# A change to a kernel

A Trainium2 kernel in Tile for eight cores. Each change is traced through the code before it is run; then its result is given, and at the end why.

## The inputs

From the reference program:

~~~python
kernel_name = 'mk_adj_ffn_d1_adj_r2_82391d'
~~~

The reference program's inputs, by name, type and shape, before any split over the cores:

~~~text
x: bfloat16 [3327, 256]
adj: bfloat16 [3327, 3327]
L0_gnn_weight: bfloat16 [256, 256]
L0_gnn_bias: bfloat16 [256]
L0_ffn_gate_w: bfloat16 [8, 256]
L0_ffn_w1: bfloat16 [8, 768, 256]
L0_ffn_w3: bfloat16 [8, 768, 256]
L0_ffn_w2: bfloat16 [8, 256, 768]
L0_ffn_sw1: bfloat16 [1536, 256]
L0_ffn_sw3: bfloat16 [1536, 256]
L0_ffn_sw2: bfloat16 [256, 1536]
~~~

## The kernel

This version passes the check below. Lines that stand in the diff are not repeated here, as marked.

~~~python
import contextlib
from concourse import bass, mybir
BF = mybir.dt.bfloat16
F32 = mybir.dt.float32
# ... lines 5 to 16 stand in the diff
def input_shard_spec():
    ex = (("core_a", "core_b", "hbm"), None, None)
    return {
        "L0_ffn_w1": ex,
        "L0_ffn_w3": ex,
        "L0_ffn_w2": ex,
        "L0_ffn_sw1": (("core_b", "hbm"), "core_a"),
        "L0_ffn_sw3": (("core_b", "hbm"), "core_a"),
        "L0_ffn_sw2": ("core_a", ("core_b", "hbm")),
    }
def kernel(tc, ins, outs):
# ... lines 28 to 39 stand in the diff
        w3r = gk.tile([128, 6, D], BF, name="w3r")
        w2r = gk.tile([128, 2, 768], BF, name="w2r")
        s1r = gk.tile([128, 3, 128], BF, name="s1r")
        s3r = gk.tile([128, 3, 128], BF, name="s3r")
        s2r = gk.tile([128, 384], BF, name="s2r")
        xo = wk.tile([TP, NJ, D], BF, name="xo")
# ... lines 46 to 69 stand in the diff
        ident = cst.tile([128, 128], BF, name="ident")
        nc.gpsimd.memset(ident[:], 1.0)
        nc.gpsimd.affine_select(out=ident[:], in_=ident[:], compare_op=OP.is_equal, fill=0.0, base=0, pattern=[[-1, 128]], channel_multiplier=1)
        ones = cst.tile([TP, TP], BF, name="ones")
# ... lines 74 to 280 stand in the diff
        ws = wk.tile([128, E, 2], F32, name="ws")
        nc.vector.tensor_copy(ws[:], wps[:])
# ... lines 283 to 321 stand in the diff
            z = 1 if j == 0 else 0
            nc.scalar.dma_start(out=out[b + z:b + TP, :], in_=every[z:TP, j, 7, :])
~~~

## The check

Each version is built for the chip and then run in the instruction-level simulator with its race detector on. The run must end, and the outputs must be finite and agree with the reference within bounds. A version can fail by a data race, a semaphore race, a deadlock, NaN or inf, wrong values, a read of memory that it has not written, or a refusal by the build. The simulator fills memory that was never written with NaN and refuses most reads of bytes that still belong to an earlier tile. Tile gives a tile its slot at its first write; tiles of one tag take their slots in the order in which the code first writes them, while other ready work may be reordered; a deadlock over slots is found when the kernel is built. The race detector takes semaphore waits and drains, with what follows from them, as order. Queue order serves between TensorE's matmuls and transposes, except in the row-tile case below; on another engine it does not order a compute instruction's write after an earlier compute instruction's read, whatever the distance. It also counts as data races, when nothing orders them, two engines on one PSUM bank and 32-partition quadrant, reads included; two matmuls from different row tiles of one tiling mode into one bank and quadrant; and two Pool instructions in which different Q7 cores both read or both write the same 16 partitions, the cores being counted from each operand's start partition. A wait on an engine's compute instruction covers its earlier compute instructions. Most reads of SBUF or PSUM bytes last written under another tensor's name are refused, padding included.

## Change 1, to the kernel above

~~~diff
--- before.py
+++ after.py
@@ -5,12 +5,14 @@
 ACT = mybir.ActivationFunctionType
 OP = mybir.AluOpType
 AX = mybir.AxisListType
+ENG = mybir.EngineType
 N = 3327
 D = 256
 NT = 26
 ROWS = 416
 TP = 104
 NJ = 4
+HR = 208
 E = 8
 CAP = 128
 EPS = 1e-5
@@ -28,12 +30,15 @@
     nc = tc.nc
     groups = [list(range(8))]
     x, adj, out = ins["x"], ins["adj"], outs[0]
-    with contextlib.ExitStack() as st_, contextlib.ExitStack() as st_g:
+    with contextlib.ExitStack() as st_, contextlib.ExitStack() as st_g, contextlib.ExitStack() as st_c:
         cst = st_.enter_context(tc.sbuf_pool(name="const", bufs=1))
         wp = st_.enter_context(tc.sbuf_pool(name="wts", bufs=1))
         wk = st_.enter_context(tc.sbuf_pool(name="work", bufs=1))
         pp = st_.enter_context(tc.psum_pool(name="ps", bufs=1))
         gk = st_g.enter_context(tc.sbuf_pool(name="gnn", bufs=1))
+        st_.enter_context(tc.manual_schedule())
+        def bank(shape, dt=F32, nm="ps"):
+            return pp.tile(shape, dt, name=nm, tag="ps", bufs=6)
         xt = gk.tile([128, NT, D], BF, name="xt")
         an = gk.tile([TP, NJ, N], BF, name="an")
         w1r = gk.tile([128, 6, D], BF, name="w1r")
@@ -46,24 +51,27 @@
         gw = cst.tile([E, D], BF, name="gw")
         wg = cst.tile([128, 2, D], BF, name="wg")
         bg = cst.tile([1, D], BF, name="bg")
-        for a, b in [(0, 4), (4, 8), (8, 14), (14, 20), (20, 25)]:
-            nc.scalar.dma_start(out=xt[:, a:b, :], in_=x[a * 128:b * 128, :].rearrange("(t p) d -> p t d", p=128))
+        ln_chunks = [(0, 3), (3, 8), (8, 14), (14, 20), (20, 24), (24, 26)]
+        for a, b in ln_chunks:
+            f = min(b, 25)
+            nc.scalar.dma_start(out=xt[:, a:f, :], in_=x[a * 128:f * 128, :].rearrange("(t p) d -> p t d", p=128))
         nc.scalar.dma_start(out=xt[:127, 25, :], in_=x[25 * 128:N, :])
         pid = nc.sync.partition_id()
         start = nc.s_assert_within(pid * ROWS - pid // 7, 0, N - ROWS, skip_runtime_bounds_check_because="the core index is in range(8)")
         arows = adj[bass.ds(start, ROWS), :].rearrange("(j p) k -> p j k", p=TP)
         cols = [0, 1024, 2048, N]
-        for c in range(3):
-            nc.sync.dma_start(out=an[:, 0:2, cols[c]:cols[c + 1]], in_=arows[:, 0:2, cols[c]:cols[c + 1]])
+        def load_adj(h):
+            for c in range(3):
+                nc.sync.dma_start(out=an[:, 2 * h:2 * h + 2, cols[c]:cols[c + 1]], in_=arows[:, 2 * h:2 * h + 2, cols[c]:cols[c + 1]])
+        load_adj(0)
         nc.sync.dma_start(out=s1r[:], in_=ins["L0_ffn_sw1"].rearrange("(p j) d -> p j d", j=3))
         nc.sync.dma_start(out=s3r[:], in_=ins["L0_ffn_sw3"].rearrange("(p j) d -> p j d", j=3))
         nc.sync.dma_start(out=s2r[:], in_=ins["L0_ffn_sw2"][:, :])
-        for c in range(3):
-            nc.sync.dma_start(out=an[:, 2:4, cols[c]:cols[c + 1]], in_=arows[:, 2:4, cols[c]:cols[c + 1]])
+        nc.sync.dma_start(out=gw[:], in_=ins["L0_ffn_gate_w"][:, :])
+        load_adj(1)
         nc.sync.dma_start(out=wg[:], in_=ins["L0_gnn_weight"].rearrange("(k p) f -> p k f", p=128))
         nc.sync.dma_start(out=bg[:], in_=ins["L0_gnn_bias"][:].unsqueeze(0))
         nc.sync.dma_start(out=xo[:], in_=x[bass.ds(start, ROWS), :].rearrange("(j p) d -> p j d", p=TP))
-        nc.sync.dma_start(out=gw[:], in_=ins["L0_ffn_gate_w"][:, :])
         nc.sync.dma_start(out=w1r[:], in_=ins["L0_ffn_w1"].rearrange("o (p j) d -> p (o j) d", j=6))
         nc.sync.dma_start(out=w3r[:], in_=ins["L0_ffn_w3"].rearrange("o (p j) d -> p (o j) d", j=6))
         nc.sync.dma_start(out=w2r[:], in_=ins["L0_ffn_w2"].rearrange("o (k p) h -> p (o k) h", p=128))
@@ -74,207 +82,330 @@
         nc.gpsimd.memset(ones[:], 1.0)
         tri = cst.tile([TP, TP], BF, name="tri")
         nc.gpsimd.affine_select(out=tri[:], in_=ones[:], compare_op=OP.is_gt, fill=0.0, base=0, pattern=[[1, TP]], channel_multiplier=-1)
-        slot1 = cst.tile([TP, CAP], F32, name="slot1")
-        nc.gpsimd.iota(slot1[:], pattern=[[1, CAP]], base=1, channel_multiplier=0, allow_small_or_imprecise_dtypes=True)
         slotb = cst.tile([TP, CAP], BF, name="slotb")
-        nc.vector.tensor_copy(slotb[:], slot1[:])
+        nc.gpsimd.iota(slotb[:], pattern=[[1, CAP]], base=1, channel_multiplier=0, allow_small_or_imprecise_dtypes=True)
         io8 = cst.tile([TP, E], F32, name="io8")
         nc.gpsimd.iota(io8[:], pattern=[[1, E]], base=0, channel_multiplier=0, allow_small_or_imprecise_dtypes=True)
-        tki = cst.tile([128, ROWS], F32, name="tki")
-        nc.gpsimd.iota(tki[:], pattern=[[1, ROWS]], base=-2 * TP, channel_multiplier=0, allow_small_or_imprecise_dtypes=True)
         tkb = cst.tile([128, ROWS], BF, name="tkb")
-        nc.vector.tensor_copy(tkb[:], tki[:])
-        own = cst.tile([TP, NJ, E], F32, name="own")
-        nc.gpsimd.iota(own[:], pattern=[[TP, NJ], [0, E]], base=-2 * TP, channel_multiplier=1, allow_small_or_imprecise_dtypes=True)
+        nc.gpsimd.iota(tkb[:], pattern=[[1, ROWS]], base=-2 * TP, channel_multiplier=0, allow_small_or_imprecise_dtypes=True)
         wr = wk.tile([TP, NJ, E, 2], BF, name="wr")
-        nc.vector.tensor_copy(wr[:, :, :, 1], own[:])
-        stx = wk.tile([128, NT, 6], F32, name="stx")
-        nc.gpsimd.memset(stx[:, 25, :], 0.0)
+        nc.gpsimd.iota(wr[:, :, :, 1], pattern=[[TP, NJ], [0, E]], base=-2 * TP, channel_multiplier=1, allow_small_or_imprecise_dtypes=True)
         epsc = cst.tile([128, 1], F32, name="epsc")
         nc.vector.memset(epsc[:], EPS)
+        mvx = wk.tile([128, NT, 2], F32, name="mvx")
+        nc.vector.memset(mvx[:, 25, :], 1.0)
         swT = wp.tile([128, 9, 128], BF, name="swT")
-        exAT = wp.tile([128, 24, 128], BF, name="exAT")
-        exBT = wp.tile([128, 12, 128], BF, name="exBT")
+        exT = wp.tile([128, 36, 128], BF, name="exT")
         shw = wp.tile([128, 8, 9, 128], BF, name="shw")
-        exA = wp.tile([128, 8, 24, 128], BF, name="exA")
+        exA = [wp.tile([128, 8, 12, 128], BF, name=f"exA{i}") for i in range(2)]
         exB = wp.tile([128, 8, 12, 128], BF, name="exB")
-        cnt = [0]
-        def evac(o, i):
-            cnt[0] += 1
-            if cnt[0] % 2:
-                nc.vector.tensor_copy(o, i)
-            else:
-                nc.scalar.copy(o, i)
-        def transposes(dst, srcs):
-            for b0 in range(0, len(srcs), 8):
-                grp = srcs[b0:b0 + 8]
-                tp = pp.tile([128, 8, 128], BF, name="tp", tag="tp", bufs=2)
-                for i, s in enumerate(grp):
-                    nc.tensor.transpose(tp[:, i, :], s, ident[:])
-                evac(dst[:, b0:b0 + len(grp), :], tp[:, :len(grp), :])
-        gT = cst.tile([128, 2, E], BF, name="gT")
-        tp = pp.tile([128, 8, 128], BF, name="tp", tag="tp", bufs=2)
-        for k in range(2):
-            nc.tensor.transpose(tp[:, k, :E], gw[:, k * 128:(k + 1) * 128], ident[:E, :E])
-        nc.vector.tensor_copy(gT[:], tp[:, :2, :E])
+        cc = st_c.enter_context(tc.collective(replica_groups=groups, shared_outs=[shw[:], exA[0][:], exA[1][:], exB[:]], sems=4))
+        def exchange(i, dst, src):
+            inc = cc.remote_dma_broadcast_einops(
+                dst.rearrange("p r b f -> p r (b f)"), src.rearrange("p b f -> p (b f)"),
+                remote_sem=cc.sems[i], repeat="R p f -> S p R f")
+            cc.wait_inc(cc.sems[i], inc, acquire=[dst[:]])
+        stx = wk.tile([128, NT, 6], F32, name="stx")
         rsx = wk.tile([128, NT], F32, name="rsx")
         nbx = wk.tile([128, NT], F32, name="nbx")
-        tmp = wk.tile([128, 4, NT], F32, name="tmp")
         kp = [128] * 25 + [127]
-        apply_on = "pavpapvpappav"
-        for a, b in [(0, 4), (4, 8), (8, 14), (14, 20), (20, 26)]:
+        how = ["pap", "papap", "pappap", "pappav", "pavp", "va"]
+        def ln_stats(t):
+            nc.vector.bn_stats(stx[:kp[t], t, :], xt[:kp[t], t, :])
+            nc.vector.bn_aggr(mvx[:kp[t], t, :], stx[:kp[t], t, :])
+        def ln_sqrt(c):
+            a, b = ln_chunks[c]
+            nc.scalar.activation(rsx[:, a:b], mvx[:, a:b, 1], ACT.Sqrt, bias=epsc[:])
+        def ln_scale(c):
+            a, b = ln_chunks[c]
+            nc.vector.reciprocal(rsx[:, a:b], rsx[:, a:b])
+            nc.vector.scalar_tensor_tensor(nbx[:, a:b], mvx[:, a:b, 0], -1.0, rsx[:, a:b], OP.mult, OP.mult)
+        def ln_apply(c, which):
+            a, b = ln_chunks[c]
             for t in range(a, b):
-                nc.vector.bn_stats(stx[:kp[t], t, :], xt[:kp[t], t, :])
-            sm_, df, vv, sd = (tmp[:, i, a:b] for i in range(4))
-            nc.gpsimd.tensor_tensor(sm_, stx[:, a:b, 1], stx[:, a:b, 4], OP.add)
-            nc.gpsimd.tensor_tensor(df, stx[:, a:b, 1], stx[:, a:b, 4], OP.subtract)
-            nc.gpsimd.tensor_tensor(vv, stx[:, a:b, 2], stx[:, a:b, 5], OP.add)
-            nc.gpsimd.tensor_scalar(df, df, 8.0, None, OP.mult)
-            nc.gpsimd.tensor_tensor(df, df, df, OP.mult)
-            nc.gpsimd.tensor_tensor(vv, vv, df, OP.add)
-            nc.scalar.activation(sd, vv, ACT.Sqrt, bias=epsc[:], scale=1.0 / D)
-            nc.vector.reciprocal(rsx[:, a:b], sd)
-            nc.vector.scalar_tensor_tensor(nbx[:, a:b], sm_, -0.5, rsx[:, a:b], OP.mult, OP.mult)
-            for t in range(a, b):
+                w = how[c][t - a]
+                if w not in which:
+                    continue
                 p = kp[t]
                 v, r, n = xt[:p, t, :], rsx[:p, t:t + 1], nbx[:p, t:t + 1]
-                how = apply_on[t % 13]
-                if how == "p":
+                if w == "p":
                     nc.gpsimd.tensor_scalar(v, v, r, n, OP.mult, OP.add)
-                elif how == "a":
+                elif w == "a":
                     nc.scalar.activation(v, v, ACT.Identity, bias=n, scale=r)
                 else:
                     nc.vector.tensor_scalar(v, v, r, n, OP.mult, OP.add)
-        HR = 2 * TP
+        G = [list(range(g, min(g + 4, NT))) for g in range(0, NT, 4)]
+        zp = [pp.tile([128, 2, HR], F32, name=f"z{h}", tag="acc", bufs=2) for h in range(2)]
+        tps, aTs = {}, {}
+        def four(tp, n=4):
+            return tp.rearrange("p a b -> p (a b)")[:, :n * HR].rearrange("p (u i) -> p u i", u=n)
+        def T(h, g):
+            tps[h, g] = tv = four(bank([128, 8, 128], BF, "tp"))
+            for u, t in enumerate(G[g]):
+                for j in range(2):
+                    nc.tensor.transpose(tv[:kp[t], u, j * TP:(j + 1) * TP], an[:, 2 * h + j, t * 128:t * 128 + kp[t]], ident[:TP, :TP])
+        def V(h, g, cp=None):
+            cp = cp or nc.scalar.copy
+            tv = tps.pop((h, g))
+            aTs[h, g] = aT = gk.tile([128, 4, HR], BF, name="aT", tag="aT", bufs=8)
+            if G[g][-1] == 25:
+                cp(aT[:, 0, :], tv[:, 0, :])
+                cp(aT[:127, 1, :], tv[:127, 1, :])
+            else:
+                cp(aT[:], tv)
+        def Z(h, g):
+            aT = aTs.pop((h, g))
+            for u, t in enumerate(G[g]):
+                for k in range(2):
+                    nc.tensor.matmul(zp[h][:, k, :], lhsT=xt[:kp[t], t, k * 128:(k + 1) * 128], rhs=aT[:kp[t], u, :], start=(t == 0 and k == 0), stop=(t == NT - 1), skip_group_check=True)
+        def transposes(dst, srcs, cp):
+            tp = bank([128, 8, 128], BF, "tp")
+            for i, s in enumerate(srcs):
+                nc.tensor.transpose(tp[:, i, :], s, ident[:])
+            cp(dst, tp[:, :len(srcs), :])
         x1 = wk.tile([TP, NJ, D], F32, name="x1")
         x1n = wk.tile([TP, NJ, D], BF, name="x1n")
         xT = wk.tile([128, 2, ROWS], BF, name="xT")
         s2 = wk.tile([TP, NJ, 6], F32, name="s2")
         mv = wk.tile([TP, NJ, 2], F32, name="mv")
         rs = wk.tile([TP, NJ], F32, name="rs")
-        lps = pp.tile([128, 512], F32, name="lps", tag="h", bufs=4)
-        for h in range(2):
-            zp = pp.tile([128, 2, HR], F32, name=f"z{h}", tag="acc", bufs=2)
-            for g0 in range(0, NT, 4):
-                ts = list(range(g0, min(g0 + 4, NT)))
-                tp = pp.tile([128, 8, 128], BF, name="tp", tag="tp", bufs=2)
-                tv = tp.rearrange("p a b -> p (a b)")[:, :4 * HR].rearrange("p (u i) -> p u i", u=4)
-                aT = gk.tile([128, 4, HR], BF, name="aT", tag="aT", bufs=8)
-                for u, t in enumerate(ts):
-                    for j in range(2):
-                        nc.tensor.transpose(tv[:kp[t], u, j * TP:(j + 1) * TP], an[:, 2 * h + j, t * 128:t * 128 + kp[t]], ident[:TP, :TP])
-                if ts[-1] == 25:
-                    nc.scalar.copy(aT[:, 0, :], tv[:, 0, :])
-                    nc.scalar.copy(aT[:127, 1, :], tv[:127, 1, :])
-                elif h == 0 or g0 % 8 == 0:
-                    nc.scalar.copy(aT[:], tv)
-                else:
-                    nc.vector.tensor_copy(aT[:], tv)
-                for u, t in enumerate(ts):
-                    for k in range(2):
-                        nc.tensor.matmul(zp[:, k, :], lhsT=xt[:kp[t], t, k * 128:(k + 1) * 128], rhs=aT[:kp[t], u, :], start=(t == 0 and k == 0), stop=(t == NT - 1), skip_group_check=True)
-                if h == 0 and g0 == 20:
-                    transposes(swT, [s1r[:, j, :] for j in range(3)] + [s3r[:, j, :] for j in range(3)] + [s2r[:, j::3] for j in range(3)])
-            zT = wk.tile([128, 2, HR], BF, name="zT", tag="zT", bufs=2)
-            nc.vector.tensor_copy(zT[:, 0, :], zp[:, 0, :])
-            nc.scalar.copy(zT[:, 1, :], zp[:, 1, :])
-            gp = pp.tile([128, 2, D], F32, name="gp", tag="h", bufs=4)
+        lg = wk.tile([TP, NJ, E], F32, name="lg")
+        zTs, gps = {}, {}
+        def z_out(h):
+            zTs[h] = zT = wk.tile([128, 2, HR], BF, name="zT", tag="zT", bufs=2)
+            nc.vector.tensor_copy(zT[:, 0, :], zp[h][:, 0, :])
+            nc.scalar.copy(zT[:, 1, :], zp[h][:, 1, :])
+        def zw(h):
+            zT = zTs[h]
+            gps[h] = gp = bank([128, 2, D], F32, "gp")
             for u in range(2):
+                nc.tensor.matmul(gp[:TP, u, :], lhsT=ones[0:1, :], rhs=bg[:], start=True, stop=False)
                 for k in range(2):
-                    nc.tensor.matmul(gp[:TP, u, :], lhsT=zT[:, k, u * TP:(u + 1) * TP], rhs=wg[:, k, :], start=(k == 0), stop=False)
-                nc.tensor.matmul(gp[:TP, u, :], lhsT=ones[0:1, :], rhs=bg[:], start=False, stop=True)
-            js = slice(2 * h, 2 * h + 2)
+                    nc.tensor.matmul(gp[:TP, u, :], lhsT=zT[:, k, u * TP:(u + 1) * TP], rhs=wg[:, k, :], start=False, stop=(k == 1))
+        def x1_stats(h):
             for j in (2 * h, 2 * h + 1):
-                nc.vector.tensor_tensor(x1[:, j, :], gp[:TP, j - 2 * h, :], xo[:, j, :], OP.add)
+                nc.vector.tensor_tensor(x1[:, j, :], gps[h][:TP, j - 2 * h, :], xo[:, j, :], OP.add)
                 nc.vector.bn_stats(s2[:, j, :], x1[:, j, :])
                 nc.vector.bn_aggr(mv[:, j, :], s2[:, j, :])
+        def x1_norm(h):
+            js = slice(2 * h, 2 * h + 2)
             nc.scalar.activation(rs[:, js], mv[:, js, 1], ACT.Sqrt, bias=epsc[:TP, :])
             nc.vector.reciprocal(rs[:, js], rs[:, js])
             for j in (2 * h, 2 * h + 1):
                 nc.vector.tensor_scalar(x1n[:, j, :], x1[:, j, :], mv[:, j, 0:1], rs[:, j:j + 1], OP.subtract, OP.mult)
-            tp = pp.tile([128, 8, 128], BF, name="tp", tag="tp", bufs=2)
-            tv = tp.rearrange("p a b -> p (a b)")[:, :2 * HR].rearrange("p (u i) -> p u i", u=2)
+        def x1_T(h):
+            tv = four(bank([128, 8, 128], BF, "tp"), 2)
             for k in range(2):
                 for j in range(2):
                     nc.tensor.transpose(tv[:, k, j * TP:(j + 1) * TP], x1n[:, 2 * h + j, k * 128:(k + 1) * 128], ident[:TP, :TP])
             nc.vector.tensor_copy(xT[:, :, h * HR:(h + 1) * HR], tv)
+        def gate(h):
+            lps = bank([128, 512], F32, "lps")
             for j in (2 * h, 2 * h + 1):
                 for k in range(2):
                     nc.tensor.matmul(lps[:TP, j * E:(j + 1) * E], lhsT=xT[:, k, j * TP:(j + 1) * TP], rhs=gT[:, k, :], start=(k == 0), stop=(k == 1))
-        transposes(exAT, [w[:, j, k * 128:(k + 1) * 128] for w in (w1r, w3r) for j in range(6) for k in range(2)])
-        transposes(exBT, [w2r[:, k, j::6] for j in range(6) for k in range(2)])
-        with tc.collective(replica_groups=groups, shared_outs=[shw[:], exA[:], exB[:]], sems=3) as cc:
-            for i, (dst, src) in enumerate(((shw, swT), (exA, exAT), (exB, exBT))):
-                inc = cc.remote_dma_broadcast_einops(
-                    dst.rearrange("p r b f -> p r (b f)"), src.rearrange("p b f -> p (b f)"),
-                    remote_sem=cc.sems[i], repeat="R p f -> S p R f")
-                cc.wait_inc(cc.sems[i], inc, acquire=[dst[:]])
-        lg = wk.tile([TP, NJ, E], F32, name="lg")
-        nc.vector.tensor_copy(lg[:], lps[:TP, :NJ * E].rearrange("p (j e) -> p j e", j=NJ))
+            js = slice(2 * h, 2 * h + 2)
+            nc.vector.tensor_copy(lg[:, js, :], lps[:TP, 2 * h * E:(2 * h + 2) * E].rearrange("p (j e) -> p j e", j=2))
+        for t in range(0, 3):
+            ln_stats(t)
+        ln_sqrt(0)
+        ln_stats(3)
+        ln_scale(0)
+        ln_apply(0, "pa")
+        for t in range(4, 8):
+            ln_stats(t)
+        ln_sqrt(1)
+        ln_stats(8)
+        ln_scale(1)
+        ln_apply(1, "pa")
+        T(0, 0); T(0, 1)
+        V(0, 0); V(0, 1)
+        for t in range(9, 14):
+            ln_stats(t)
+        ln_sqrt(2)
+        ln_stats(14)
+        ln_scale(2)
+        ln_apply(2, "pa")
+        T(0, 2); T(0, 3)
+        V(0, 2); V(0, 3)
+        Z(0, 0)
+        for t in range(15, 20):
+            ln_stats(t)
+        ln_sqrt(3)
+        ln_stats(20)
+        ln_scale(3)
+        ln_apply(3, "pa")
+        for t in range(21, 24):
+            ln_stats(t)
+        Z(0, 1)
+        T(0, 4)
+        V(0, 4)
+        ln_sqrt(4)
+        ln_stats(24)
+        ln_scale(4)
+        ln_stats(25)
+        ln_apply(4, "pa")
+        ln_sqrt(5)
+        ln_apply(3, "v")
+        ln_apply(4, "v")
+        ln_scale(5)
+        Z(0, 2)
+        T(0, 5); T(0, 6)
+        V(0, 5)
+        ln_apply(5, "av")
+        V(0, 6)
+        Z(0, 3)
+        stp = [s1r[:, j, :] for j in range(3)] + [s3r[:, j, :] for j in range(3)] + [s2r[:, j::3] for j in range(3)]
+        transposes(swT[:, 0:8, :], stp[0:8], nc.vector.tensor_copy)
+        tp = bank([128, 8, 128], BF, "tp")
+        nc.tensor.transpose(tp[:, 0, :], stp[8], ident[:])
+        gT = cst.tile([128, 2, E], BF, name="gT")
+        for k in range(2):
+            nc.tensor.transpose(tp[:, 1 + k, :E], gw[:, k * 128:(k + 1) * 128], ident[:E, :E])
+        nc.vector.tensor_copy(swT[:, 8, :], tp[:, 0, :])
+        nc.vector.tensor_copy(gT[:], tp[:, 1:3, :E])
+        exchange(0, shw, swT)
+        Z(0, 4)
+        T(1, 0)
+        V(1, 0)
+        Z(0, 5)
+        T(1, 1)
+        V(1, 1)
+        Z(0, 6)
+        z_out(0)
+        T(1, 2)
+        V(1, 2)
+        Z(1, 0)
+        zw(0)
+        x1_stats(0)
+        T(1, 3)
+        V(1, 3)
+        Z(1, 1)
+        x1_norm(0)
+        T(1, 4)
+        V(1, 4)
+        Z(1, 2)
+        T(1, 5); T(1, 6)
+        V(1, 5); V(1, 6)
+        Z(1, 3)
+        x1_T(0)
+        Z(1, 4)
+        Z(1, 5)
+        gate(0)
+        Z(1, 6)
+        z_out(1)
+        src = [w[:, hh * 3 + c, k * 128:(k + 1) * 128] for hh in range(2) for w in (w1r, w3r) for c in range(3) for k in range(2)]
+        src += [w2r[:, k, j::6] for j in range(6) for k in range(2)]
+        transposes(exT[:, 0:8, :], src[0:8], nc.scalar.copy)
+        zw(1)
+        x1_stats(1)
+        x1_norm(1)
+        transposes(exT[:, 8:16, :], src[8:16], nc.scalar.copy)
+        exchange(1, exA[0], exT[:, 0:12, :])
+        transposes(exT[:, 16:24, :], src[16:24], nc.scalar.copy)
+        exchange(2, exA[1], exT[:, 12:24, :])
+        st_g.close()
+        fk = st_.enter_context(tc.sbuf_pool(name="ffn", bufs=1, reuse_waits="tile"))
+        gsh = fk.tile([128, 12, ROWS], BF, name="gsh")
+        def shared_h(h, m):
+            hs = slice(h * HR, (h + 1) * HR)
+            hp = [bank([128, 2, HR], F32, f"h{v}") for v in range(2)]
+            for v in range(2):
+                for u in range(2):
+                    q, jj = divmod(m + u, 3)
+                    for k in range(2):
+                        nc.tensor.matmul(hp[v][:, u, :], lhsT=shw[:, k * 4 + q, v * 3 + jj, :], rhs=xT[:, k, hs], start=(k == 0), stop=(k == 1))
+            sl = fk.tile([128, 2, HR], BF, name="sl", tag="sl", bufs=3)
+            nc.scalar.activation(sl[:], hp[0][:], ACT.Silu)
+            nc.vector.tensor_tensor(gsh[:, m:m + 2, hs], sl[:], hp[1][:], OP.mult)
         mx = wk.tile([TP, NJ, 8], F32, name="mx")
         ix = wk.tile([TP, NJ, 8], mybir.dt.uint32, name="ix")
         ixf = wk.tile([TP, NJ, 2], F32, name="ixf")
-        for j in range(NJ):
-            nc.vector.max(mx[:, j, :], lg[:, j, :])
-            nc.vector.max_index(ix[:, j, :], mx[:, j, :], lg[:, j, :])
-        nc.vector.tensor_copy(ixf[:], ix[:, :, 0:2])
         bc = lambda ap: ap.to_broadcast([TP, NJ, E])
         iob = io8[:].unsqueeze(1).to_broadcast([TP, NJ, E])
         mk = wk.tile([TP, NJ, E], F32, name="mk")
         m2 = wk.tile([TP, NJ, E], F32, name="m2")
         mb = wk.tile([TP, NJ, E], BF, name="mb")
-        nc.vector.tensor_tensor(mk[:], iob, bc(ixf[:, :, 0:1]), OP.is_equal)
-        nc.vector.tensor_tensor(m2[:], iob, bc(ixf[:, :, 1:2]), OP.is_equal)
-        nc.vector.tensor_tensor(mk[:], mk[:], m2[:], OP.add)
-        nc.vector.tensor_copy(mb[:], mk[:])
         dl = wk.tile([TP, NJ, E], F32, name="dl")
         th = wk.tile([TP, NJ, E], F32, name="th")
         den = wk.tile([TP, NJ, E], F32, name="den")
         ex = wk.tile([TP, NJ, E], F32, name="ex")
         sm = wk.tile([TP, NJ, 1], F32, name="sm")
-        nc.vector.tensor_tensor(dl[:], lg[:], bc(mx[:, :, 0:1]), OP.subtract)
-        nc.scalar.activation(th[:], dl[:], ACT.Tanh, scale=0.5)
-        nc.vector.tensor_scalar(den[:], th[:], -1.0, 1.0, OP.mult, OP.add)
-        nc.vector.reciprocal(den[:], den[:])
-        nc.vector.scalar_tensor_tensor(ex[:], th[:], 1.0, den[:], OP.add, OP.mult)
-        nc.vector.tensor_reduce(sm[:], ex[:], AX.X, OP.add)
-        nc.vector.reciprocal(sm[:], sm[:])
-        nc.vector.tensor_tensor(ex[:], ex[:], mk[:], OP.mult)
-        nc.vector.tensor_tensor(wr[:, :, :, 0], ex[:], bc(sm[:]), OP.mult)
-        st_g.close()
-        fk = st_.enter_context(tc.sbuf_pool(name="ffn", bufs=1, reuse_waits="tile"))
-        qps = pp.tile([128, 512], F32, name="qps", tag="h", bufs=4)
-        for j in range(NJ):
-            for i in range(j + 1):
-                nc.tensor.matmul(qps[:TP, j * E:(j + 1) * E], lhsT=(tri if i == j else ones)[:], rhs=mb[:, i, :], start=(i == 0), stop=(i == j))
         pos = wk.tile([TP, NJ, E], F32, name="pos")
-        nc.vector.scalar_tensor_tensor(pos[:], qps[:TP, :NJ * E].rearrange("p (j e) -> p j e", j=NJ), 1.0, mk[:], OP.add, OP.mult)
         pm = fk.tile([TP, NJ, E, CAP], BF, name="pm")
-        for e in range(E):
+        def top2(h):
+            for j in (2 * h, 2 * h + 1):
+                nc.vector.max(mx[:, j, :], lg[:, j, :])
+                nc.vector.max_index(ix[:, j, :], mx[:, j, :], lg[:, j, :])
+        def masks():
+            nc.vector.tensor_copy(ixf[:], ix[:, :, 0:2])
+            nc.vector.tensor_tensor(mk[:], iob, bc(ixf[:, :, 0:1]), OP.is_equal)
+            nc.vector.tensor_tensor(m2[:], iob, bc(ixf[:, :, 1:2]), OP.is_equal)
+            nc.vector.tensor_tensor(mk[:], mk[:], m2[:], OP.add)
+            nc.vector.tensor_copy(mb[:], mk[:])
+            nc.vector.tensor_tensor(dl[:], lg[:], bc(mx[:, :, 0:1]), OP.subtract)
+            nc.scalar.activation(th[:], dl[:], ACT.Tanh, scale=0.5)
+        def prefix():
+            qps = bank([128, 512], F32, "qps")
             for j in range(NJ):
-                nc.vector.tensor_scalar(pm[:, j, e, :], slotb[:], pos[:, j, e:e + 1], None, OP.is_equal)
-        gsh = fk.tile([128, 12, ROWS], BF, name="gsh")
-        for h in range(2):
-            hs = slice(h * HR, (h + 1) * HR)
-            for m in range(0, 12, 2):
-                hp = [pp.tile([128, 2, HR], F32, name=f"h{v}", tag="h", bufs=4) for v in range(2)]
-                for v in range(2):
-                    for u in range(2):
-                        q, jj = divmod(m + u, 3)
-                        for k in range(2):
-                            nc.tensor.matmul(hp[v][:, u, :], lhsT=shw[:, k * 4 + q, v * 3 + jj, :], rhs=xT[:, k, hs], start=(k == 0), stop=(k == 1))
-                sl = fk.tile([128, 2, HR], BF, name="sl", tag="sl", bufs=3)
-                nc.scalar.activation(sl[:], hp[0][:], ACT.Silu)
-                nc.vector.tensor_tensor(gsh[:, m:m + 2, hs], sl[:], hp[1][:], OP.mult)
+                for i in range(j + 1):
+                    nc.tensor.matmul(qps[:TP, j * E:(j + 1) * E], lhsT=(tri if i == j else ones)[:], rhs=mb[:, i, :], start=(i == 0), stop=(i == j))
+            nc.vector.scalar_tensor_tensor(pos[:], qps[:TP, :NJ * E].rearrange("p (j e) -> p j e", j=NJ), 1.0, mk[:], OP.add, OP.mult)
+        def onehots(eng, es):
+            for e in es:
+                for j in range(NJ):
+                    eng.tensor_scalar(pm[:, j, e, :], slotb[:], pos[:, j, e:e + 1], None, OP.is_equal)
+        def scores():
+            nc.vector.tensor_scalar(den[:], th[:], -1.0, 1.0, OP.mult, OP.add)
+            nc.vector.reciprocal(den[:], den[:])
+            nc.vector.scalar_tensor_tensor(ex[:], th[:], 1.0, den[:], OP.add, OP.mult)
+            nc.vector.tensor_reduce(sm[:], ex[:], AX.X, OP.add)
+            nc.vector.reciprocal(sm[:], sm[:])
+            nc.vector.tensor_tensor(ex[:], ex[:], mk[:], OP.mult)
+            nc.vector.tensor_tensor(wr[:, :, :, 0], ex[:], bc(sm[:]), OP.mult)
+        top2(0)
+        shared_h(0, 0)
+        shared_h(0, 2)
+        x1_T(1)
+        shared_h(0, 4)
+        gate(1)
+        top2(1)
+        transposes(exT[:, 24:32, :], src[24:32], nc.scalar.copy)
+        transposes(exT[:, 32:36, :], src[32:36], nc.scalar.copy)
+        exchange(3, exB, exT[:, 24:36, :])
+        st_c.close()
+        shared_h(0, 6)
+        masks()
+        shared_h(0, 8)
+        prefix()
+        onehots(nc.gpsimd, (6, 7))
+        onehots(nc.vector, (0,))
+        shared_h(0, 10)
+        onehots(nc.vector, (1,))
+        shared_h(1, 0)
+        scores()
+        for i, m in enumerate((2, 4, 6, 8)):
+            shared_h(1, m)
+            onehots(nc.vector, (2 + i,))
+        shared_h(1, 10)
+        acc = [pp.tile([128, 2, D], F32, name=f"acc{i}", tag="acc", bufs=2) for i in range(2)]
+        def shared_out(j):
+            for m in range(12):
+                q, jj = divmod(m, 3)
+                nc.tensor.matmul(acc[j // 2][:TP, j % 2, :], lhsT=gsh[:, m, j * TP:(j + 1) * TP], rhs=shw[:, q::4, 6 + jj, :], start=(m == 0 and j % 2 == 0), stop=False, skip_group_check=True)
         xg = fk.tile([128, 2, E * CAP], BF, name="xg")
         pmf = pm.rearrange("p j e s -> p j (e s)")
-        for half in range(2):
+        def gather(half):
             for k in range(2):
-                xp = pp.tile([128, 512], F32, name="xp", tag="h", bufs=4)
+                xp = bank([128, 512], F32, "xp")
                 for j in range(NJ):
                     nc.tensor.matmul(xp[:], lhsT=x1n[:, j, k * 128:(k + 1) * 128], rhs=pmf[:, j, half * 512:(half + 1) * 512], start=(j == 0), stop=(j == NJ - 1))
-                evac(xg[:, k, half * 512:(half + 1) * 512], xp[:])
-        wps = pp.tile([128, E, 2], F32, name="wps", tag="tp", bufs=2)
+                (nc.vector.tensor_copy if k else nc.scalar.copy)(xg[:, k, half * 512:(half + 1) * 512], xp[:])
+        shared_out(0)
+        shared_out(1)
+        gather(0)
+        gather(1)
+        wps = bank([128, E, 2], F32, "wps")
         for e in range(E):
             for j in range(NJ):
                 nc.tensor.matmul(wps[:, e, :], lhsT=pm[:, j, e, :], rhs=wr[:, j, e, :], start=(j == 0), stop=(j == NJ - 1))
@@ -283,39 +414,42 @@
         pt = fk.tile([128, E, ROWS], BF, name="pt")
         for e in range(E):
             nc.vector.tensor_scalar(pt[:, e, :], tkb[:], ws[:, e, 1:2], ws[:, e, 0:1], OP.is_equal, OP.mult)
-        acc = [pp.tile([128, 2, D], F32, name=f"acc{i}", tag="acc", bufs=2) for i in range(2)]
-        for j in range(NJ):
-            for m in range(12):
-                q, jj = divmod(m, 3)
-                nc.tensor.matmul(acc[j // 2][:TP, j % 2, :], lhsT=gsh[:, m, j * TP:(j + 1) * TP], rhs=shw[:, q::4, 6 + jj, :], start=(m == 0 and j % 2 == 0), stop=False, skip_group_check=True)
+        shared_out(2)
+        shared_out(3)
         ge = fk.tile([128, E, 6, CAP], BF, name="ge")
-        for e in range(E):
-            for hh in range(2):
-                hp = [pp.tile([128, 512], F32, name=f"h{v}", tag="h", bufs=4) for v in range(2)]
-                for v in range(2):
-                    for c in range(3):
-                        for k in range(2):
-                            nc.tensor.matmul(hp[v][:, c * 128:(c + 1) * 128], lhsT=exA[:, e, v * 12 + (hh * 3 + c) * 2 + k, :], rhs=xg[:, k, e * CAP:(e + 1) * CAP], start=(k == 0), stop=(k == 1))
-                sl = fk.tile([128, 512], BF, name="sle", tag="sle", bufs=3)
-                nc.scalar.activation(sl[:, :384], hp[0][:, :384], ACT.Silu)
-                nc.vector.tensor_tensor(ge[:, e, hh * 3:hh * 3 + 3, :], sl[:, :384].rearrange("p (c s) -> p c s", c=3), hp[1][:, :384].rearrange("p (c s) -> p c s", c=3), OP.mult)
+        def expert_h(e, hh):
+            hp = [bank([128, 3, CAP], F32, f"h{v}") for v in range(2)]
+            for v in range(2):
+                for c in range(3):
+                    for k in range(2):
+                        nc.tensor.matmul(hp[v][:, c, :], lhsT=exA[hh][:, e, v * 6 + c * 2 + k, :], rhs=xg[:, k, e * CAP:(e + 1) * CAP], start=(k == 0), stop=(k == 1))
+            sl = fk.tile([128, 3, CAP], BF, name="sle", tag="sle", bufs=3)
+            nc.scalar.activation(sl[:], hp[0][:], ACT.Silu)
+            nc.vector.tensor_tensor(ge[:, e, hh * 3:hh * 3 + 3, :], sl[:], hp[1][:], OP.mult)
         ye = fk.tile([128, E, D], BF, name="ye")
-        for e in range(E):
-            yp = pp.tile([128, 512], F32, name="yp", tag="tp", bufs=2)
+        def expert_y(e):
+            yp = bank([128, 512], F32, "yp")
             for c in range(6):
                 nc.tensor.matmul(yp[:, :D], lhsT=ge[:, e, c, :], rhs=exB[:, e, 2 * c:2 * c + 2, :], start=(c == 0), stop=(c == 5))
-            evac(ye[:, e, :], yp[:, :D])
+            (nc.vector.tensor_copy if e % 2 else nc.scalar.copy)(ye[:, e, :], yp[:, :D])
+        for e in range(E):
+            expert_h(e, 0)
+        for e in range(E):
+            expert_h(e, 1)
+            if e >= 6:
+                expert_y(e - 6)
+        for e in range(2, E):
+            expert_y(e)
         om = fk.tile([TP, NJ, D], BF, name="om")
         every = fk.tile([TP, NJ, 8, D], BF, name="every")
-        for j in range(NJ):
-            for e in range(E):
-                nc.tensor.matmul(acc[j // 2][:TP, j % 2, :], lhsT=pt[:, e, j * TP:(j + 1) * TP], rhs=ye[:, e, :], start=False, stop=(e == E - 1), skip_group_check=True)
-            nc.vector.tensor_tensor(om[:, j, :], acc[j // 2][:TP, j % 2, :], x1[:, j, :], OP.add)
+        ob = out[0:7 * ROWS, :].rearrange("(r j p) d -> j p r d", p=TP, j=NJ)
         with tc.collective(replica_groups=groups, shared_outs=[every[:]], sems=NJ) as cc:
             for j in range(NJ):
+                for e in range(E):
+                    nc.tensor.matmul(acc[j // 2][:TP, j % 2, :], lhsT=pt[:, e, j * TP:(j + 1) * TP], rhs=ye[:, e, :], start=False, stop=(e == E - 1), skip_group_check=True)
+                nc.vector.tensor_tensor(om[:, j, :], acc[j // 2][:TP, j % 2, :], x1[:, j, :], OP.add)
                 inc = cc.remote_dma_broadcast_einops(every[:, j, :, :], om[:, j, :], remote_sem=cc.sems[j], repeat="R p d -> S p R d")
                 cc.wait_inc(cc.sems[j], inc, acquire=[every[:, j, :, :]])
-        ob = out[0:7 * ROWS, :].rearrange("(r j p) d -> j p r d", p=TP, j=NJ)
         for j in range(NJ):
             nc.sync.dma_start(out=ob[j], in_=every[:, j, 0:7, :])
             b = 7 * ROWS - 1 + j * TP
~~~

### Trace

1. The diff, in order.
 - Constants `ENG` and `HR`; a new stack `st_c`; `tc.manual_schedule()`; `bank()` with tag "ps", bufs=6.
 - Loads: six x chunks, `load_adj`, and `gw` moved earlier.
 - Iotas write bf16 directly into `slotb`, `tkb` and `wr[..., 1]`; `mvx` replaces the hand-made statistics.
 - `exAT` and `exBT` become `exT`; `exA` becomes two tiles; one collective stays open with `sems=4` and four exchanges.
 - LayerNorm, adjacency transposes, gate, top-2, shared FFN and experts become helpers called in an explicit order. `st_g.close()` moves.
 - The last matmuls move inside the final collective.

2. LayerNorm coverage. Chunks are 0-3, 3-8, 8-14, 14-20, 20-24, 24-26, and the `how` strings have lengths 3, 5, 6, 6, 4, 2.
 - `ln_sqrt(1)` follows statistics 3 and 4..7. `ln_sqrt(3)` follows 14 and 15..19. `ln_sqrt(5)` follows 24 and 25.
 - The "v" tiles are 19, 22 and 24. They are applied by `ln_apply(3, "v")`, `ln_apply(4, "v")` and `ln_apply(5, "av")`, ahead of `Z(0, 4)`, `Z(0, 5)` and `Z(0, 6)`.
 - `Z(0, 3)` reads 12..15; chunk 2 and the "pa" part of chunk 3 (14 p, 15 a) were issued earlier.

3. Does `ln_sqrt(5)` read an unwritten row? It reads `mvx[:, 24:26, 1]` on 128 partitions, while tile 25 fills only 127. `nc.vector.memset(mvx[:, 25, :], 1.0)` wrote partition 127 first, so the value is finite. The removed `stx` memset has no remaining reader: `bn_aggr` reads `stx[:127, 25, :]`, which `bn_stats` wrote.

4. Direct bf16 iotas. `slotb` holds 1..128, `tkb` holds -208..207, and `wr` reaches 312+103-208 = 207. All are integers within ±256, exact in bf16. The removed copies carried no other data.

5. PSUM size. "acc" takes 2 banks and "ps" 6, eight in all. The largest "ps" tile is 2048 bytes ([128,8,128] bf16 or 512 fp32), which is one bank.

6. Can six slots lock under a fixed order? `T(0,0)`..`T(0,5)` take slots 0..5, and `T(0,6)` needs slot 0, whose reader `V(0,0)` is earlier in the code. A middle case: `shared_h` takes two slots and both are read by its last two lines. Last case: each `expert_h` takes two, read before the next call, and `expert_y` takes one and copies it out. Every slot's sixth successor comes after its readers, so program order itself is a valid execution. z0 and z1 use "acc" slots 0 and 1; acc0 and acc1 follow both `z_out` calls.

7. `aT` has 8 slots and 14 tiles. The ninth, `V(1, 1)`, needs the tile of group (0,0), consumed by `Z(0, 0)`. The fourteenth needs (0,5), consumed by `Z(0, 5)`, issued earlier. `zT` has one slot per half.

8. Accumulation bits. In `zw` the bias matmul is first with `start=True`. The Trainium skill's PSUM page says a first matmul clears the bits of the whole bank in the quadrants it writes. For u=1 this clears u=0's bits, but u=0's three matmuls are finished and its data stays. `z` and `acc` start once per bank, with the second half finding clear bits.

9. A bank shared by a K=128 transpose and K=8 gate transposes, `tp[:, 0, :]` and `tp[:, 1 + k, :E]`: do row tiles collide? The conflict is between row tiles of one tiling mode; a full-height tile and a 32-row tile are different modes, and all outputs are disjoint. Eight bf16 columns are an even, aligned run, so the paired writes are right.

10. Weight indices. `src` index is hh*12 + v*6 + c*2 + k for 0..23, then w2 for 24..35. `exchange(1)` carries 0..11 into `exA[0]`, `exchange(2)` 12..23, `exchange(3)` 24..35. `expert_h` reads `v * 6 + c * 2 + k`, a match. Transposes of 0..7 and 8..15 precede exchange 1, 16..23 precede exchange 2, and 24..35 precede exchange 3. Semaphores 0..3 are each used once per core with a wait, and every core sends before its matching wait, so no ring of waits shows.

11. Are the shared weights read before the wait? `shared_h(0, 0)` follows `exchange(0, shw, swT)` and its `acquire=[dst[:]]`. `exA` and `exB` readers follow `st_c.close()`.

12. `st_g.close()` now stands before `transposes(exT[:, 24:32, :], src[24:32], ...)`, which reads `w2r`, a tile of that closed pool. Which bytes could be overwritten? Filled by first write, gk holds xt 13312, an about 26624, s1r/s3r/s2r 2304, w1r 3072, w3r 3072, so w2r starts near 48384. Before its last read, the new pool has written only `gsh` (9984) and `sl` (3 × 832 = 2496), about 12480 bytes, over `xt`. By declaration order w2r starts near 46080, with the same result. `pm` is first written after `exchange(3...)`.

13. Could a later ffn tile race with that read? The region near 48 KB belongs to late tiles such as `ye`, `om` or `every`. Expert outputs need `exB`, which waits on exchange 3, which needs the w2r transposes. The data chain orders them. What remains is whether the builder accepts a use after the pool was closed; the printed lines do not settle it. `reuse_waits="tile"` indicates waits per overlapped tile, not on the whole closed pool.

14. Routing order. `top2(1)` follows `gate(1)`; `masks` needs both halves and follows. One-hots: Pool makes 6 and 7, Vector 0, 1 and 2..5, eight in all, before `gather`. Both write separate `pm` slices. `scores` fills `wr[..., 0]` before the `wps` matmuls. `onehots(nc.gpsimd, ...)` reads and writes SBUF only.

15. Last stage. `shared_out(0..3)` precedes the expert adds, and `expert_y` covers 0, 1, then 2..7. For each j, `om[:, j]` is written before its broadcast, with its own semaphore. `ob` is only moved.

16. Weighing. Order, slots, indices and values close. The riskiest access is the read of `w2r` after `st_g.close()`; its bytes are untouched because only `gsh` and `sl` precede it, and the exchange chain holds later tiles back. A refusal of that late use is the main danger; the likelier forecast is a pass.

Verdict before the run: it passes the check (chance of passing: 60 in 100).

### Result

The version deadlocked.

~~~text
concourse.bass_interp.DeadlockException: Deadlock detected!
Tile h1_696 (needed by I-701, InstMatmult from kernel.py::317) is waiting for a slot of tag 'ps' of pool 'ps' (bufs=6); all of that tag's slots are held by h0_663, h0_676, h0_695, h1_664, h1_677, tp_689.
If the tiles on a line above must be live at the same time, raise bufs= for their tag or give some of them another tag.
Core 0, ins I-641, BassTilePoolBoundary (release boundary of pool gnn) from kernel.py::307 deadlocked waiting for instruction I-721, InstMatmult from kernel.py::164 to complete in instruction I-641
Core 0, ins I-641, BassTilePoolBoundary (release boundary of pool gnn) from kernel.py::307 deadlocked waiting for instruction I-722, InstMatmult from kernel.py::164 to complete in instruction I-641
Core 0, ins I-641, BassTilePoolBoundary (release boundary of pool gnn) from kernels/tile_
~~~

## Trying a fix

The message has boundary I-641 of pool gnn waiting for I-721 and I-722, transposes issued by `transposes`; its remainder is cut. After `st_g.close()` only `src[24:36]` still reads a gnn tile, `w2r`. The boundary needs those reads, while ffn tiles `sl` and `gsh` wait for it. The first two `shared_h` calls therefore keep four "ps" slots, h0/h1_663, 664, 676, 677; `x1_T(1)` takes tp_689 and the third call h0_695. h1_696 is the seventh, and I-701 stands before I-721 in TensorE's order, so the cycle closes. The moved `st_g.close()` set it off; `reuse_waits="tile"` does not remove this boundary. No gnn access may follow the close. Allocating `w2r` from `wk` supplies that and keeps the planned order, whereas moving the transposes would change it.

~~~diff
--- before.py
+++ after.py
@@ -44,5 +44,5 @@
         w1r = gk.tile([128, 6, D], BF, name="w1r")
         w3r = gk.tile([128, 6, D], BF, name="w3r")
-        w2r = gk.tile([128, 2, 768], BF, name="w2r")
+        w2r = wk.tile([128, 2, 768], BF, name="w2r")
         s1r = gk.tile([128, 3, 128], BF, name="s1r")
         s3r = gk.tile([128, 3, 128], BF, name="s3r")
~~~

All remaining gnn readers precede the close, so the boundary can finish, `sl` and `gsh` can be written, and the six "ps" slots turn over. The new cost is 3072 bytes per partition that ffn cannot reuse. Const about 4 KB, wts 103680, work about 17.4 KB and ffn about 68.5 KB total near 194 KB, below the roughly 208 KiB usable. A race or semaphore fault hidden behind the deadlock is the larger risk; a pass is likelier. Chance of passing: 80 in 100.

The patched version passed the check.

The pass confirms that taking `w2r` out of pool gnn cures the deadlock and that no other fault stops the check; the patched version was not run on a chip. That `sl` and `gsh` wait for the boundary remains an inference. It gives up reuse of 3072 bytes per partition. "No gnn access may follow the close" is too strong: the cycle also needs earlier work waiting on ffn tiles. Transposing `w2r` before the close is another mend.

## Why change 1 failed

A pool's release boundary waits for the users of its tiles, including those issued after the close; the message shows this. Under a fixed order, such a late user must not stand behind work that needs the new pool. Before the change, all the w2 transposes stood ahead of `st_g.close()`, so no `gnn` reader was left behind it.

On a chip. The build stops while the instructions are being ordered, so no program exists and nothing reaches a chip.

The trace in hindsight. Step 12 found the right lines but asked mainly whether bytes of `w2r` would be overwritten. Step 13 then took `reuse_waits="tile"` as a sign of "waits per overlapped tile, not on the whole closed pool", which nothing printed established. It framed the remaining danger as a refusal of the late use, and never walked the order with a wait on the whole pool.

Step 6 gave each call its right number of slots, but "program order itself is a valid execution" was false: it left out the boundary. Treating `st_g.close()` as an event that waits for the w2 transposes, and walking `shared_h(0, 0)` to `shared_h(0, 4)` with `sl` and `gsh` unwritable, fills the six slots before those transposes.

The byte sums in step 12 do not decide the case. Step 16 repeats the gap: its "Order, slots, indices and values close" is false for order and slots. The patched version keeps the call order and changes only the pool of `w2r`, which shows that the late transposes were harmful only as users of `gnn`.

To carry over. When a manually ordered kernel closes a pool and opens another, list every later instruction that still reads the closed pool's tiles, and check whether it stands behind work that needs the new pool's tiles. Include the pool boundary in the slot count.
